# A change to a kernel

A Trainium2 kernel in raw Bass. Each change is traced through the code before it is run; then its result is given, and at the end why.

## The inputs

The reference program's inputs, by name, type and shape:

~~~text
x: float32 [8, 64, 512]
ctx_1024: float32 [8, 1601, 512]
mask_SxS2_ik0: int32 [64, 1601]
L0_xattn_Wq: float32 [512, 512]
L0_xattn_Wk: float32 [512, 512]
L0_xattn_Wv: float32 [512, 512]
L0_xattn_gru_wih: float32 [1536, 512]
L0_xattn_gru_whh: float32 [1536, 512]
L0_xattn_gru_bih: float32 [1536]
L0_xattn_gru_bhh: float32 [1536]
L0_xattn_slot_norm_w: float32 [512]
L0_xattn_input_norm_w: float32 [512]
L0_attn_ln_w: float32 [512]
L0_attn_ln_b: float32 [512]
L0_attn_A_log: float32 [512, 16]
L0_attn_B_mat: float32 [512, 16]
L0_attn_C_mat: float32 [512, 16]
L0_attn_D_vec: float32 [512]
L0_attn_out_w: float32 [512, 512]
L0_attn_out_b: float32 [512]
L0_attn_ln2_w: float32 [512]
L0_attn_ln2_b: float32 [512]
L0_attn_ffn1_w: float32 [2048, 512]
L0_attn_ffn1_b: float32 [2048]
L0_attn_ffn2_w: float32 [512, 2048]
L0_attn_ffn2_b: float32 [512]
L0_ffn_conv_w: float32 [512, 512, 3]
L0_ffn_conv_b: float32 [512]
L0_ffn_wqkv: float32 [1536, 512]
L0_ffn_bqkv: float32 [1536]
L0_ffn_wo: float32 [512, 512]
L0_ffn_bo: float32 [512]
L0_ffn_ln1_g: float32 [512]
L0_ffn_ln1_b: float32 [512]
L0_ffn_gate_w: float32 [512, 8]
L0_ffn_gate_b: float32 [8]
L0_ffn_w1: float32 [8, 512, 2048]
L0_ffn_b1: float32 [8, 2048]
L0_ffn_w2: float32 [8, 2048, 512]
L0_ffn_b2: float32 [8, 512]
L0_ffn_ln2_g: float32 [512]
L0_ffn_ln2_b: float32 [512]
L1_xattn_Wq: float32 [512, 512]
L1_xattn_bq: float32 [512]
L1_xattn_Wk: float32 [512, 512]
L1_xattn_bk: float32 [512]
L1_xattn_Wv: float32 [512, 512]
L1_xattn_bv: float32 [512]
L1_xattn_Wo: float32 [512, 512]
L1_xattn_bo: float32 [512]
L1_attn_Wq: float32 [512, 512]
L1_attn_bq: float32 [512]
L1_attn_Wk: float32 [512, 512]
L1_attn_bk: float32 [512]
L1_attn_Wv: float32 [512, 512]
L1_attn_bv: float32 [512]
L1_attn_Wo: float32 [512, 512]
L1_attn_bo: float32 [512]
L1_ffn_router_w: float32 [512, 8]
L1_ffn_w1: float32 [8, 512, 2048]
L1_ffn_w2: float32 [8, 2048, 512]
~~~

## The kernel

This version passes the check below. Parts that the changes do not touch are left out, as marked.

~~~python
import numpy as np
import concourse.bass as bass
from concourse import mybir
from contextlib import ExitStack, contextmanager
FP32, BF16, I32 = mybir.dt.float32, mybir.dt.bfloat16, mybir.dt.int32
ALU, ACT, AX = mybir.AluOpType, mybir.ActivationFunctionType, mybir.AxisListType
B, S, D = 8, 64, 512
T = B * S
P = 128
KC = D // P
M = 1601
MT = -(-M // P)
MP = MT * P
MLAST = M - (MT - 1) * P
HALF = [(0, 7), (7, MT - 7)]
H, HD = 16, 32
G = H // KC
E_, F = 8, 2048
FS = F // D
CAP = T // E_
N_STATE = 16
# ... lines 22 to 27 stand in the diff
SMALL += [f"s3.conv{k}" for k in range(3)] + ["s3.wq", "s3.wk", "s3.wv", "s3.wo"]
SMALL += ["s4.wq", "s4.wk", "s4.wv", "s4.wo", "s5.wq", "s5.wk", "s5.wv", "s5.wo"]
AT = {n: i for i, n in enumerate(SMALL)}
VECS = [("slot_w", 4), ("in_w", 4), ("bih", 12), ("bhh", 12), ("ln_w", 4), ("ln_b", 4), ("D", 4), ("out_b", 4),
        ("ln2_w", 4), ("ln2_b", 4), ("ffn1_b", 16), ("ffn2_b", 4), ("conv_b", 4), ("bqkv", 12), ("bo3", 4),
        ("ln1_g", 4), ("ln1_b", 4), ("ln2_g", 4), ("ln2b3", 4), ("b1", 16 * E_), ("b2", 4 * E_),
        ("bq4", 4), ("bk4", 4), ("bo4", 4), ("bq5", 4), ("bk5", 4), ("bo5", 4)]
VAT, _n = {}, 0
for _k, _w in VECS:
# ... lines 37 to 43 stand in the diff
    _n += _w
NROW = _n
SQ = ["ident", "ones_d", "ones", "blockmask", "causal", "earlier", "rot"]
class Marks:
    def __init__(self):
        self.at, self.per = {}, {}
class Steps:
    def __init__(self, sems, own_key, marks, new):
        self.sems, self.own_key, self.marks, self.new = sems, own_key, marks, new
        self.count, self.i, self.inside = {}, None, None
    def load(self, key, name=None, by=16):
        self.count[key] = self.count.get(key, 0) + by
# ... lines 56 to 63 stand in the diff
        key, n, loop = self.marks.at.get(name, (self.own_key, 1, None))
        per, reps = self.marks.per.get((loop, key), (0, 1))
        if loop is None:
            return self.sems[key], n
        if loop == self.inside:
            assert n - per * back >= 0, (name, n, per)
            return self.sems[key], n - per * back + self.i * per
        return self.sems[key], n + per * (reps - 1)
    def last(self, *names, back=0):
        last = {}
        for name in names:
            key, n, _ = self.marks.at.get(name, (self.own_key, 1, None))
            if n >= last.get(key, (0, None))[0]:
                last[key] = n, name
        return [self.done(name, back) for _, name in last.values()]
    def own(self):
        n = self.count.get(self.own_key, 0)
        if self.inside is not None:
            n = n + self.i * self.marks.per.get((self.inside, self.own_key), (0, 1))[0]
        return self.sems[self.own_key], n
    @contextmanager
    def loop(self, eng, name, reps):
        before = dict(self.count)
        with eng.Fori(0, reps) as i:
            self.i, self.inside = i, name
            yield i
        self.i, self.inside = None, None
        for key, n in list(self.count.items()):
            per = n - before.get(key, 0)
            if per:
                self.new.per[name, key] = (per, reps)
                self.count[key] = n + per * (reps - 1)
# ... lines 96 to 99 left out
def build(nc, marks, new, t, stages=(1, 2, 3, 4, 5, 6)):
    ctx = ExitStack()
    with ctx:
        def sb(name, shape, dt=FP32):
            return ctx.enter_context(nc.sbuf_tensor(name, shape, dt))
        X = sb("X", [P, KC, T])
        TS = [sb(f"T{k}", [P, KC, T]) for k in range(6)]
        ring = [sb(f"ring{s}", [P, KC, D]) for s in range(RING)]
        RA, RB, RC = (sb(n, [P, MT * D]) for n in ("RA", "RB", "RC"))
        n0 = HALF[0][1]
        CT = [RA[:, 0:KC * n0 * P].rearrange("p (c m) -> p c m", c=KC),
              RA[:, KC * n0 * P:KC * MP].rearrange("p (c m) -> p c m", c=KC)]
        CN = [RB[:, 0:n0 * D].rearrange("p (m d) -> p m d", d=D),
# ... lines 113 to 117 left out
        C = {n: sq[:, k, :] for k, n in enumerate(SQ)}
        vec = sb("vec", [P, NVEC])
# ... lines 120 to 122 left out
        RN = sb("RN", [P, B, MT])
        bsum = sb("bsum", [P, 12])
        inws = sb("inws", [P, 4])
        rstd = sb("rstd", [P, T])
        misc = sb("misc", [P, 512])
        idb = sb("idb", [P, P], BF16)
        PR = sb("PR", [P, MP])
        PTs = sb("PTs", [P, MT, P])
        maskneg = sb("maskneg", [P, MP], BF16)
        QB = sb("QB", [P, KC, P])
        PS = ctx.enter_context(nc.psum_tensor("PS", [P, 8, 512], FP32))
# ... lines 134 to 136 left out
        def row(name, n):
            return rows[:, RAT[name]:RAT[name] + n]
        sems = {n: ctx.enter_context(nc.semaphore(n)) for n in sem_names()}
        block = ctx.enter_context(nc.Block())
        def bank(k, n=512):
            return PS[:, k, 0:n]
# ... lines 143 to 150 left out
        for st in (4, 5):
# ... lines 152 to 155 left out
        slot, before, place = {}, {}, 0
        last = [None] * RING
# ... lines 158 to 172 left out
        bank_reader = {}
        def linear_pe(pe, at, tag, terms, banks, outs, after=()):
# ... lines 175 to 190 left out
        def linear_out(act, at, tag, banks, outs, op):
            for n, oc in enumerate(outs):
                act.wait_ge(*at.done(f"{tag}.{oc}"))
                op(bank(banks[n % len(banks)]), oc).then_inc(*at.step(f"{tag}.{oc}.out"))
        def norm_pe(pe, at, tag, x, after, centred=True):
# ... lines 196 to 211 left out
        def norm_act(act, at, tag, x, after=(), centred=True, xc=None):
# ... lines 213 to 215 left out
            act.activation(TS[5][:, :, :], xc[:, :, :], ACT.Square).then_inc(*at.step(f"{tag}.square"))
            act.wait_ge(*at.done(f"{tag}.eps"))
            act.activation(rstd[:, :], rstd[:, :], ACT.Sqrt).then_inc(*at.step(f"{tag}.root"))
        def norm_dve(dve, at, tag, x, y, eps, w=None, b=None, centred=True, xc=None):
            if centred:
                dve.wait_ge(*at.done(f"{tag}.mean"))
                dve.tensor_tensor(xc[:, :, :], x[:, :, :], bank(7).unsqueeze(1).broadcast_to([P, KC, T]),
                                      ALU.subtract).then_inc(*at.step(f"{tag}.centred"))
# ... lines 224 to 226 left out
            dve.tensor_scalar(rstd[:, :], bank(6), eps, None, ALU.add).then_inc(*at.step(f"{tag}.eps"))
            dve.wait_ge(*at.done(f"{tag}.root"))
            dve.reciprocal(rstd[:, :], rstd[:, :]).then_inc(*at.step())
            dve.wait_ge(*at.own())
            for c in range(KC):
                if w:
                    op = dve.scalar_tensor_tensor(out=y[:, c, :], in0=xc[:, c, :], scalar=v(w, c), in1=rstd[:, :],
                                                    op0=ALU.mult, op1=ALU.mult)
                else:
                    op = dve.tensor_tensor(y[:, c, :], xc[:, c, :], rstd[:, :], ALU.mult)
                op.then_inc(*at.step(f"{tag}.scaled"))
            if b:
                dve.wait_ge(*at.own())
                for c in range(KC):
                    dve.tensor_scalar(y[:, c, :], y[:, c, :], v(b, c), None, ALU.add).then_inc(*at.step())
# ... lines 242 to 270 stand in the diff
                p, L = f"s1.{it}", f"s1.{it}.loop"
# ... lines 272 to 327 stand in the diff
                linear_pe(pe, at, f"{p}.z", [(f"{p}.wih1", SN), (f"{p}.whh1", SL)], (0, 1, 2, 3), range(KC))
                linear_pe(pe, at, f"{p}.gx", [(f"{p}.wih2", SN)], (4, 5, 6, 7), range(KC))
                linear_pe(pe, at, f"{p}.gh", [(f"{p}.whh2", SL)], (0, 1, 2, 3), range(KC))
                if it < 2:
                    pe.wait_ge(*at.done(f"{p}.sl"))
        def s1_act(act, at):
            norm_act(act, at, "s1.ln", X, xc=SN)
# ... lines 335 to 371 stand in the diff
                    act.activation(ZG[:, c, :], bank(c), ACT.Sigmoid, bias=bsum[:, 4 + c:5 + c]).then_inc(*at.step(f"{p}.z.{c}.out"))
                for c in range(KC):
                    act.wait_ge(*at.done(f"{p}.pre.{c}"))
# ... lines 375 to 446 stand in the diff
                    dve.wait_ge(*at.own())
                    dve.tensor_tensor(SL[:, c, :], SL[:, c, :], UP[:, c, :], ALU.add).then_inc(*at.step(f"{p}.sl"))
            dve.wait_ge(*at.own())
            dve.tensor_tensor(X[:, :, :], X[:, :, :], SL[:, :, :], ALU.add).then_inc(*at.step("x1"))
        HB = [RB4[0], RB4[1]]
        def expert_pe(pe, at, tag, w, x, inloop):
            def hidden(s):
                pe.wait_ge(*at.done(w("a", s)))
                for oc in range(KC):
                    if s:
                        pe.wait_ge(*at.done(f"{tag}.h{s - 1}.{oc}.out"))
                    elif inloop:
                        pe.wait_ge(*at.done(f"{tag}.h3.{oc}.out", back=1))
# ... lines 460 to 464 left out
            def output(s):
                pe.wait_ge(*at.done(w("b", s)))
                for oc in range(KC):
                    if s == 0 and inloop:
                        pe.wait_ge(*at.done(f"{tag}.y{oc}.out", back=1))
# ... lines 470 to 486 left out
        def expert_act(act, at, tag, func, bias, inloop):
            for s in range(FS):
                if s >= 2:
                    act.wait_ge(*at.done(f"{tag}.Y{s - 2}"))
                elif inloop:
                    act.wait_ge(*at.done(f"{tag}.Y{s + 2}", back=1))
# ... lines 493 to 498 left out
        def s2_pool(pool, at):
            pool.wait_ge(*at.done("s2.decay"))
            pool.tensor_tensor(pw[:, 0], abc[:, 1], abc[:, 2], ALU.mult).then_inc(*at.step())
            for j in range(1, S):
                pool.wait_ge(*at.own())
                pool.tensor_tensor(pw[:, j], pw[:, j - 1], abc[:, 0], ALU.mult).then_inc(*at.step("s2.powers"))
# ... lines 505 to 526 left out
        def s2_dve(dve, at):
# ... lines 528 to 531 left out
            dve.tensor_reduce(kconv[:, :, :].rearrange("p c j -> p j c"), pw, AX.X, ALU.add).then_inc(*at.step())
            dve.wait_ge(*at.own())
            dve.tensor_tensor(kconv[:, :, 0:1], kconv[:, :, 0:1], vec[:, VAT["D"]:VAT["D"] + 4].unsqueeze(2), ALU.add).then_inc(*at.step())
# ... lines 535 to 575 left out
        def attn_pe(pe, at, tag, Q, V, ready):
            def scores(bp):
                pe.wait_ge(*at.done(f"{tag}.kb{bp}"))
                for g in range(KC):
                    if bp:
                        pe.wait_ge(*at.done(f"{tag}.masked{bp - 1}"))
                    elif bank_reader.get(g):
                        pe.wait_ge(*at.done(bank_reader[g]))
                    mm = pe.matmul(bank(g), Q[:, g, bp * P:(bp + 1) * P], KBD[bp % 2][:, g, :], start=True, stop=True)
                mm.then_inc(*at.step(f"{tag}.S{bp}"))
# ... lines 586 to 623 left out
        def attn_dve(dve, at, tag, O, mask):
            mx, sm = misc[:, 0:H], misc[:, 16:16 + H]
# ... lines 626 to 682 left out
        def gate_dve(dve, at, tag, bias):
            ps = PS[:, 0, 0:32].rearrange("p (a e) -> p a e", e=E_)
            bc = lambda a: a.unsqueeze(2).broadcast_to([P, 4, E_])
            dve.wait_ge(*at.done(f"{tag}.logits"))
            if bias:
                dve.tensor_tensor(ga, ps, row("gate_b", E_).unsqueeze(1).broadcast_to([P, 4, E_]), ALU.add).then_inc(*at.step(f"{tag}.logits.out"))
# ... lines 689 to 806 left out
        TG = [(k, min(4, MT - k)) for k in range(0, MT, 4)]
        SCALE = HD ** -0.5
        def s4_pool(pool, at):
            if 3 in stages:
                pool.wait_ge(*at.done("s3.x5"))
            with at.loop(pool, "s4.loop", B) as b:
                for h in (0, 1):
                    m0, mt = HALF[h]
# ... lines 815 to 817 left out
        def s4_pe(pe, at):
# ... lines 819 to 822 left out
            def keys_values(h):
                m0, mt = HALF[h]
# ... lines 825 to 852 left out
            def scores(p):
                g, a = p // 2, p % 2
                if p:
                    pe.wait_ge(*at.done(f"s4.exp{p - 1}"))
                else:
                    for due in at.last(*(f"s4.K{h}.{n}.out" for n in range(8) for h in (0, 1))):
                        pe.wait_ge(*due)
                    pe.wait_ge(*at.done("s4.qd"))
                for j in range(4):
                    pe.matmul(bank(j, MB), QD[:, g, a * P:(a + 1) * P], KT[:, g, j * MB:(j + 1) * MB], start=True, stop=False)
                    mm = pe.matmul(bank(j, MB), idb[:, :], maskneg[:, j * MB:(j + 1) * MB], start=False, stop=True)
                mm.then_inc(*at.step(f"s4.S{p}"))
# ... lines 865 to 900 left out
        def s4_act(act, at):
# ... lines 902 to 904 left out
            with at.loop(act, "s4.loop", B) as b:
                for h in (0, 1):
                    m0, mt = HALF[h]
# ... lines 908 to 913 left out
                for p in range(NP):
# ... lines 915 to 921 left out
                    for k in (0, 2):
                        m0, n = TG[k]
# ... lines 924 to 928 left out
        def s4_dve(dve, at):
# ... lines 930 to 940 left out
            with at.loop(dve, "s4.loop", B) as b:
# ... lines 942 to 945 left out
                for h in (0, 1):
                    m0, mt = HALF[h]
                    for j in range(mt):
                        dve.wait_ge(*at.done(f"s4.V{h}.{j}"))
                        dve.tensor_tensor(VT[:, m0 + j, :], bank(4 + (m0 + j) % 2), row("bv4", D), ALU.add).then_inc(*at.step(f"s4.V{h}.{j}.out"))
# ... lines 951 to 956 left out
                for p in range(NP):
                    mx, nm, sm = (misc[:, k + p % 2:k + 1 + p % 2] for k in (2, 4, 8))
# ... lines 959 to 962 left out
                    if p:
                        for k in (1, 3):
                            m0, n = TG[k]
# ... lines 966 to 977 left out
                for k in (1, 3):
                    m0, n = TG[k]
# ... lines 980 to 1151 left out
        def s6_dve(dve, at):
# ... lines 1153 to 1157 left out
            bc = lambda a: a.unsqueeze(2).broadcast_to([P, 4, E_])
            iota_e = row("iota_e", 32).rearrange("p (a e) -> p a e", e=E_)
            dve.wait_ge(*at.own())
            dve.tensor_reduce(gate6, ga, AX.X, ALU.max).then_inc(*at.step())
            dve.wait_ge(*at.own())
            dve.tensor_tensor(val, ga, bc(gate6), ALU.is_equal).then_inc(*at.step())
            dve.wait_ge(*at.own())
            dve.scalar_tensor_tensor(out=val, in0=val, scalar=-128.0, in1=iota_e, op0=ALU.mult, op1=ALU.add).then_inc(*at.step())
            dve.wait_ge(*at.own())
            dve.tensor_reduce(idx6, val, AX.X, ALU.min).then_inc(*at.step())
            dve.wait_ge(*at.own())
            dve.tensor_tensor(oh, val, bc(idx6), ALU.is_equal).then_inc(*at.step("s6.onehot"))
            dve.wait_ge(*at.done("s6.pos"))
            dve.tensor_tensor(val, PS[:, 1, 0:32].rearrange("p (a e) -> p a e", e=E_), oh, ALU.mult).then_inc(*at.step("s6.pos.out"))
            dve.wait_ge(*at.own())
            dve.tensor_reduce(pos6, val, AX.X, ALU.add).then_inc(*at.step())
            dve.wait_ge(*at.own())
            dve.tensor_scalar(over6, pos6, float(CAP), 16384.0, ALU.is_ge, ALU.mult).then_inc(*at.step())
            dve.tensor_scalar(slot6, idx6, float(CAP), 128.0 * CAP, ALU.mult, ALU.add).then_inc(*at.step())
            dve.wait_ge(*at.own())
            dve.tensor_tensor(slot6, slot6, pos6, ALU.add).then_inc(*at.step())
            dve.wait_ge(*at.own())
            dve.tensor_tensor(slot6, slot6, over6, ALU.add).then_inc(*at.step())
            dve.wait_ge(*at.own())
            for tt in range(4):
                dve.tensor_scalar(SEL[:, tt, :], row("iota_slot", D), slot6[:, tt:tt + 1], None, ALU.is_equal).then_inc(*at.step())
            dve.wait_ge(*at.own())
            for tt in range(4):
                dve.tensor_scalar(SELG[:, tt, :], SEL[:, tt, :], gate6[:, tt:tt + 1], None, ALU.mult).then_inc(*at.step("s6.sel"))
            for due in at.last(*(f"s6.ein{k}.out" for k in range(4))):
                dve.wait_ge(*due)
            with at.loop(dve, "s6.loop", E_ // 2) as j:
                for k in (0, 1):
                    q = f"s6.{k}"
                    dve.wait_ge(*at.done(f"{q}.h3", back=1))
                    dve.tensor_copy(EB[k], EIN[:, :, bass.ds(j * (2 * S) + k * S, S)]).then_inc(*at.step(f"{q}.eb"))
                for k in (0, 1):
                    q = f"s6.{k}"
                    for s in range(FS):
# ... lines 1197 to 1201 left out
                        else:
                            dve.wait_ge(*at.done(f"s6.1.y{s + 2}", back=1))
                        dve.tensor_copy(HT[s % 2], PS[:, 2 + s % 2, 0:KC * S].rearrange("p (c s) -> p c s", c=KC)).then_inc(*at.step(f"{q}.ht{s}.out"))
                    dve.wait_ge(*at.done(f"{q}.y3"))
                    dve.tensor_copy(YS[k * S:(k + 1) * S, j, :], PS[k * S:(k + 1) * S, 4 + k, :]).then_inc(*at.step(f"{q}.y.out"))
            for dc in range(KC):
                dve.wait_ge(*at.done(f"s6.out{dc}"))
                dve.tensor_tensor(X[:, dc, :], X[:, dc, :], bank(dc), ALU.add).then_inc(*at.step("x6"))
        @block.sync
        def _(sync):
            at = Steps(sems, "out_stored", marks, new)
            for dst, src, name in ((X[:, :, :], t["x"], "x"), (sq[:, :, :], t["squares"], "x"), (vec[:, :], t["vecs"], "consts"),
                                   (rows[:, :], t["rows"], "consts"), (gw[:, :, :, :], t["gates"], "consts"), (RC[:, 1600:1792].rearrange("p (a b) -> p a b", a=3), t["abc"], "consts")):
                sync.dma_start(dst, src).then_inc(*at.load("consts_loaded", name))
            at.same("abc", "consts"); at.same("x", "consts")
            for name, tile in order:
                if tile is not None:
                    if before[name]:
                        sync.wait_ge(*at.done(before[name] + ".used"))
                    sync.dma_start(ring[slot[name]][:, :, :], t["tiles"][tile]).then_inc(*at.load(f"weights_loaded{slot[name]}", name))
# ... lines 1222 to 1224 left out
                if name == "s3.moe":
                    with at.loop(sync, "s3.loop", E_) as i:
                        for k, x in enumerate(EXPERT):
                            prev = EXPERT[(k - RING) % 8]
                            sync.wait_ge(*at.done(f"{name}.{prev}.used", back=0 if k >= RING else 1))
                            sync.dma_start(ring[k % RING][:, :, :], t["experts3"][i, k]).then_inc(*at.load(f"weights_loaded{k % RING}", f"{name}.{x}"))
                else:
                    with at.loop(sync, "s6.loop", E_ // 2) as i:
                        for n in range(16):
                            prev = (n - RING) % 16
                            sync.wait_ge(*at.done(f"{name}.{prev // 8}.{EXPERT[prev % 8]}.used", back=0 if n >= RING else 1))
                            sync.dma_start(ring[n % RING][:, :, :], t["experts6"][i, n]).then_inc(*at.load(f"weights_loaded{n % RING}", f"{name}.{n // 8}.{EXPERT[n % 8]}"))
            sync.wait_ge(*at.done(f"x{max(stages)}"))
            sync.dma_start(t["out"], X[:, :, :]).then_inc(*at.load("out_stored", "stored"))
            sync.wait_ge(sems["out_stored"], 16)
        @block.gpsimd
        def _(pool):
            at = Steps(sems, "pool_done", marks, new)
            if 1 in stages:
                s1_pool(pool, at)
                pool.wait_ge(*at.done("x1"))
            pool.dma_start(PR[:, :].bitcast(I32), t["mask"]).then_inc(*at.load("mask_loaded", "mask"))
            for s, part in ((2, s2_pool), (3, s3_pool), (4, s4_pool), (5, s5_pool)):
                if s in stages:
                    part(pool, at)
        @block.scalar
        def _(act):
            at = Steps(sems, "scalar_done", marks, new)
            for s, part in ((1, s1_act), (2, s2_act), (3, s3_act), (4, s4_act), (5, s5_act), (6, s6_act)):
                if s in stages:
                    part(act, at)
        @block.tensor
# ... lines 1257 to 1262 stand in the diff
        @block.vector
# ... lines 1264 to 1270 stand in the diff
def _tiles(w, n=None):
    a, b = w.shape[0] // D, w.shape[1] // D
    return w.reshape(a, KC, P, b, D).transpose(0, 3, 2, 1, 4).reshape(a * b, P, KC, D)
def layout(i):
    f = lambda n: np.asarray(i[n])
    feat = lambda a: a.reshape(T, D).T.reshape(KC, P, T).transpose(1, 0, 2)
    ctx = np.zeros((B, MP, D), np.float32)
# ... lines 1278 to 1286 left out
    tiles += [f(f0 + "wqkv")[k * D:(k + 1) * D].T for k in range(3)] + [f(f0 + "wo").T]
    tiles += [f("L1_xattn_" + n) for n in ("Wq", "Wk", "Wv", "Wo")] + [f("L1_attn_" + n).T for n in ("Wq", "Wk", "Wv", "Wo")]
    experts = lambda w1, w2: np.stack([np.concatenate([(_tiles(w1[x]) if ab == "a" else _tiles(w2[x]))[int(s):int(s) + 1]
                                       for ab, s in ("a0", "a1", "b0", "a2", "b1", "a3", "b2", "b3")]) for x in range(E_)])
    src = dict(slot_w=g + "slot_norm_w", in_w=g + "input_norm_w", bih=g + "gru_bih", bhh=g + "gru_bhh", ln_w=a0 + "ln_w",
               ln_b=a0 + "ln_b", D=a0 + "D_vec", out_b=a0 + "out_b", ln2_w=a0 + "ln2_w", ln2_b=a0 + "ln2_b",
               ffn1_b=a0 + "ffn1_b", ffn2_b=a0 + "ffn2_b", conv_b=f0 + "conv_b", bqkv=f0 + "bqkv", bo3=f0 + "bo",
               ln1_g=f0 + "ln1_g", ln1_b=f0 + "ln1_b", ln2_g=f0 + "ln2_g", ln2b3=f0 + "ln2_b", b1=f0 + "b1", b2=f0 + "b2",
               bq4="L1_xattn_bq", bk4="L1_xattn_bk", bo4="L1_xattn_bo", bq5="L1_attn_bq", bk5="L1_attn_bk", bo5="L1_attn_bo")
# ... lines 1296 to 1302 stand in the diff
    same = (r[:, None] // S) == (r[None] // S)
    rot = np.zeros((P, P), np.float32)
    rot[r[1::2], r[::2]] = -1
    rot[r[::2], r[1::2]] = 1
    squares = np.stack([np.eye(P), np.full((P, P), 1 / D), np.ones((P, P)), np.where(same, 0, NEG),
                        np.where(same & (r[None] <= r[:, None]), 0, NEG), r[:, None] < r[None], rot]).astype(np.float32)
    ang = np.outer(np.arange(S, dtype=np.float32), (1.0 / np.float32(10000.0) ** (np.arange(0, HD, 2, dtype=np.float32) / HD)))
    ang = np.tile(ang[:, (r % HD) // 2].T, (1, B)).astype(np.float32)
# ... lines 1311 to 1337 left out
~~~

## The check

Each version is built for the chip and then run in the instruction-level simulator with its race detector on. The run must end, and the outputs must be finite and agree with the reference within bounds. A version can fail by a data race, a semaphore race, a deadlock, NaN or inf, wrong values, a read of memory that it has not written, or a refusal by the build. The simulator fills memory that was never written with NaN and refuses most reads of bytes that still belong to an earlier tile.

## Change 1, to the kernel above

~~~diff
--- before.py
+++ after.py
@@ -22,6 +22,7 @@
 RING = 4
 MB = MP // 4
 NEG = -1e30
+AHEAD = 100
 S1_TILES = ["wq", "wk", "wv"] + [f"{w}{g}" for g in range(3) for w in ("wih", "whh")]
 SMALL = [f"s1.{n}" for n in S1_TILES]
 SMALL += ["s2.out"] + [f"s2.{w}{j}" for j in range(FS) for w in ("ffn1_", "ffn2_")]
@@ -37,7 +38,7 @@
     VAT[_k] = _n
     _n += _w
 NVEC = _n
-ROWS = [("gate_b", 8), ("bv3", D), ("bv4", D), ("bv5", D), ("iota_slot", D), ("iota_e", 4 * E_)]
+ROWS = [("gate_b", 8), ("bv3", D), ("bv4", D), ("bv5", D), ("iota_slot", D), ("iota_e", 4 * E_), ("in_last", 1)]
 RAT, _n = {}, 0
 for _k, _w in ROWS:
     RAT[_k] = _n
@@ -56,8 +57,8 @@
         if name:
             self.new.at[name] = (key, self.count[key], self.inside)
         return self.sems[key], by
-    def step(self, name=None):
-        return self.load(self.own_key, name, 1)
+    def step(self, name=None, by=1):
+        return self.load(self.own_key, name, by)
     def same(self, name, other=None):
         self.new.at[name] = self.new.at[other] if other else (self.own_key, self.count[self.own_key], self.inside)
     def done(self, name, back=0):
@@ -242,29 +243,47 @@
             at.same(f"{tag}.done")
         SL, SN, UP, RG, ZG = TS[0], TS[1], TS[2], TS[3], TS[4]
         ss = PR[0:S, 0:MP]
-        st = PTs[:, 0:7, :].rearrange("p m k -> p (m k)")
-        ST = [st[:, 0:7 * S].rearrange("p (m k) -> p m k", k=S), st[:, 448:448 + 6 * S].rearrange("p (m k) -> p m k", k=S)]
-        AR = [RC[:, 0:7 * S].rearrange("p (m k) -> p m k", k=S), RC[:, 448:448 + 6 * S].rearrange("p (m k) -> p m k", k=S)]
-        UN = RC[0:S, 1024:1536]
-        stat = [misc[:, 0:8], misc[:, 8:16]]
-        ssq = misc[:, 16:16 + MT]
-        rden = misc[0:S, 32:33]
+        W1 = MT * S
+        ptf = PTs[:, :, :].rearrange("p m k -> p (m k)")
+        rgf = RG[:, :, :].rearrange("p c t -> p (c t)")
+        A_ = [ptf[:, u * W1:(u + 1) * W1].rearrange("p (m k) -> p m k", k=S) for u in (0, 1)]
+        AR = [rgf[:, u * W1:(u + 1) * W1].rearrange("p (m k) -> p m k", k=S) for u in (0, 1)]
+        UN = [RC[0:S, u * D:(u + 1) * D] for u in (0, 1)]
+        asum = [RC[:, 1024 + u * S:1088 + u * S] for u in (0, 1)]
+        stat = [[misc[:, 64 * u + 8 * k:64 * u + 8 * k + 8] for k in range(4)] for u in (0, 1)]
+        ssq = [misc[:, 128 + 16 * u:128 + 16 * u + MT] for u in (0, 1)]
+        rden = [misc[0:S, 160 + u:161 + u] for u in (0, 1)]
         sqs = TS[5][:, 0, :]
-        qb = QB[:, :, 0:S]
+        qb = [QB[:, :, u * S:(u + 1) * S] for u in (0, 1)]
+        SPLIT = MT - 4
+        CNB = RC[:, 1792:1792 + SPLIT * D].rearrange("p (m d) -> p m d", d=D)
+        cn_all = RB[:, 0:MT * D].rearrange("p (m d) -> p m d", d=D)
+        def cn(u, m):
+            if u == 0:
+                return cn_all[:, m, :]
+            return CNB[:, m, :] if m < SPLIT else ZG[:, m - SPLIT, :]
         def s1_pool(pool, at):
             for it in range(3):
                 L = f"s1.{it}.loop"
-                with at.loop(pool, L, B) as b:
-                    for h in (0, 1):
-                        m0, mt = HALF[h]
-                        pool.wait_ge(*at.done(f"{L}.S{h}", back=1))
+                if it:
+                    for due in at.last(*(f"s1.{it - 1}.z.{c}.out" for c in range(KC)), f"s1.{it - 1}.sl"):
+                        pool.wait_ge(*due)
+                with at.loop(pool, L, B // 2) as b:
+                    for u in (0, 1):
+                        for h in (0, 1):
+                            m0, mt = HALF[h]
+                            pool.wait_ge(*at.done(f"{L}.S{h}.{1 - u}", back=1 - u))
+                            pool.nop(nofuse=True)
+                            pool.dma_start(CT[h][:, :, :], t["ctxT"][b * 2 + u, :, :, m0 * P:(m0 + mt) * P])\
+                                .then_inc(*at.load(f"ctxT_loaded{h}", f"{L}.ct{h}.{u}"))
+                        pool.wait_ge(*at.done(f"{L}.U.{u}", back=1))
                         pool.nop(nofuse=True)
-                        pool.dma_start(CT[h][:, :, :], t["ctxT"][b, :, :, m0 * P:(m0 + mt) * P]).then_inc(*at.load(f"ctxT_loaded{h}", f"{L}.ct{h}"))
-                    for h in (0, 1):
-                        m0, mt = HALF[h]
-                        pool.wait_ge(*at.done(f"{L}.U", back=1))
-                        pool.nop(nofuse=True)
-                        pool.dma_start(CN[h][:, :, :], t["ctxN"][b, :, m0:m0 + mt, :]).then_inc(*at.load(f"ctxN_loaded{h}", f"{L}.cn{h}"))
+                        if u == 0:
+                            pool.dma_start(cn_all, t["ctxN"][b * 2]).then_inc(*at.load("ctxN_loaded0", f"{L}.cn.0"))
+                        else:
+                            pool.dma_start(CNB, t["ctxN"][b * 2 + 1, :, 0:SPLIT, :]).then_inc(*at.load("ctxN_loaded1"))
+                            pool.dma_start(ZG[:, :, :], t["ctxN"][b * 2 + 1, :, SPLIT:MT, :])\
+                                .then_inc(*at.load("ctxN_loaded1", f"{L}.cn.1"))
         def s1_pe(pe, at):
             norm_pe(pe, at, "s1.ln", X, ["x"])
             for it in range(3):
@@ -272,56 +291,72 @@
                 norm_pe(pe, at, f"{p}.rms", SL, [], centred=False)
                 linear_pe(pe, at, f"{p}.q", [(f"{p}.wq", SN)], (0, 1, 2, 3), range(KC), [f"{p}.rms.done"])
                 linear_pe(pe, at, f"{p}.qk", [(f"{p}.wk", UP)], (0, 1, 2, 3), range(KC), [f"{p}.q.{c}.out" for c in range(KC)])
-                with at.loop(pe, L, B) as b:
-                    for h in (0, 1):
-                        m0, mt = HALF[h]
-                        w = mt * S
-                        if h == 0:
-                            pe.wait_ge(*at.done(f"{L}.qb"))
-                            pe.wait_ge(*at.done(f"{p}.qk.3.out"))
-                        pe.wait_ge(*at.done(f"{L}.ct{h}"))
-                        pe.wait_ge(*at.done(f"{L}.S{h}.out", back=1))
-                        for j in (0, 1):
-                            for c in range(KC):
-                                mm = pe.matmul(PS[0:S, 2 * h + j, 0:w], qb[:, c, :], CT[h][:, c, j * w:(j + 1) * w],
-                                                  start=(c == 0), stop=(c == KC - 1))
-                        mm.then_inc(*at.step(f"{L}.S{h}"))
-                    for h in (0, 1):
-                        m0, mt = HALF[h]
-                        pe.wait_ge(*at.done(f"{L}.S{h}.out"))
-                        pe.wait_ge(*at.done(f"{L}.st{h}", back=1))
-                        pe.nop(nofuse=True)
-                        for j in range(mt):
-                            mm = pe.transpose(PS[:, 4 + h, j * S:(j + 1) * S], ss[:, (m0 + j) * P:(m0 + j + 1) * P],
-                                                 C["ident"][0:S, 0:S])
-                        mm.then_inc(*at.step(f"{L}.T{h}"))
-                    pe.wait_ge(*at.done(f"{L}.ut", back=1))
-                    for h in (0, 1):
-                        m0, mt = HALF[h]
-                        pe.wait_ge(*at.done(f"{L}.ar{h}"))
-                        pe.wait_ge(*at.done(f"{L}.cn{h}"))
-                        for j in range(mt):
-                            m = m0 + j
-                            k = P if m < MT - 1 else MLAST
-                            mm = pe.matmul(PS[0:S, 7, 0:1], ST[h][0:k, j, :], C["ones"][0:k, 0:1],
-                                              start=(m == 0), stop=(m == MT - 1))
-                        if h:
-                            mm.then_inc(*at.step(f"{L}.den"))
-                        else:
-                            pe.wait_ge(*at.done(f"{L}.un", back=1))
-                        for j in range(mt):
-                            m = m0 + j
-                            mm = pe.matmul(PS[0:S, 6, :], AR[h][:, j, :], CN[h][:, j, :],
-                                              start=(m == 0), stop=(m == MT - 1))
-                    mm.then_inc(*at.step(f"{L}.U"))
-                    pe.wait_ge(*at.done(f"{L}.un"))
+                def scores(u, h):
+                    m0, mt = HALF[h]
+                    w = mt * S
+                    if h == 0:
+                        pe.wait_ge(*at.done(f"{L}.qb.{u}"))
+                    pe.wait_ge(*at.done(f"{L}.ct{h}.{u}"))
+                    if u == 0:
+                        pe.wait_ge(*at.done(f"{p}.qk.3.out"))
+                    pe.wait_ge(*at.done(f"{L}.S{h}.{1 - u}.out", back=1 - u))
+                    for j in (0, 1):
+                        for c in range(KC):
+                            mm = pe.matmul(PS[0:S, 2 * h + j, 0:w], qb[u][:, c, :], CT[h][:, c, j * w:(j + 1) * w],
+                                           start=(c == 0), stop=(c == KC - 1))
+                    mm.then_inc(*at.step(f"{L}.S{h}.{u}"))
+                def transposes(u, h):
+                    m0, mt = HALF[h]
+                    pe.wait_ge(*at.done(f"{L}.S{h}.{u}.out"))
+                    if u:
+                        pe.wait_ge(*at.done(f"{L}.st{h}.0"))
+                    else:
+                        pe.wait_ge(*at.done(f"{L}.ut.{h}", back=1))
+                    pe.nop(nofuse=True)
+                    for j in range(mt):
+                        mm = pe.transpose(PS[:, 4 + h, j * S:(j + 1) * S], ss[:, (m0 + j) * P:(m0 + j + 1) * P],
+                                          C["ident"][0:S, 0:S])
+                    mm.then_inc(*at.step(f"{L}.T{h}.{u}"))
+                def updates(u, h):
+                    m0, mt = HALF[h]
+                    pe.wait_ge(*at.done(f"{L}.ar{h}.{u}"))
+                    if h == 0:
+                        pe.wait_ge(*at.done(f"{L}.cn.{u}"))
+                        pe.wait_ge(*at.done(f"{L}.un.{u}", back=1))
+                    for m in range(m0, m0 + mt):
+                        mm = pe.matmul(PS[0:S, 6 + u, :], AR[u][:, m, :], cn(u, m), start=(m == 0), stop=(m == MT - 1))
+                    if h:
+                        mm.then_inc(*at.step(f"{L}.U.{u}"))
+                def totals(u):
+                    pe.wait_ge(*at.done(f"{L}.asum.{u}"))
+                    pe.wait_ge(*at.done(f"{L}.st{u}.1"))
+                    pe.matmul(PS[0:S, 4 + u, 448:449], asum[u], C["ones"][:, 0:1], start=True, stop=True)\
+                        .then_inc(*at.step(f"{L}.den.{u}"))
+                def turn(u):
+                    pe.wait_ge(*at.done(f"{L}.un.{u}"))
                     pe.nop(nofuse=True)
                     for c in range(KC):
-                        mm = pe.transpose(PS[:, 7, 128 + c * S:128 + (c + 1) * S], UN[:, c * P:(c + 1) * P],
-                                             C["ident"][0:S, 0:S])
-                    mm.then_inc(*at.step(f"{L}.UT"))
-                bank_reader.update({k: f"{L}.S{k // 2}.out" for k in range(4)})
-                bank_reader.update({4: f"{L}.st0", 5: f"{L}.st1", 6: f"{L}.un", 7: f"{L}.ut"})
+                        mm = pe.transpose(PS[:, 4 + u, c * S:(c + 1) * S], UN[u][:, c * P:(c + 1) * P], C["ident"][0:S, 0:S])
+                    mm.then_inc(*at.step(f"{L}.UT.{u}"))
+                with at.loop(pe, L, B // 2) as b:
+                    scores(0, 0)
+                    scores(0, 1)
+                    transposes(0, 0)
+                    scores(1, 0)
+                    transposes(0, 1)
+                    scores(1, 1)
+                    transposes(1, 0)
+                    updates(0, 0)
+                    transposes(1, 1)
+                    updates(0, 1)
+                    totals(0)
+                    updates(1, 0)
+                    turn(0)
+                    totals(1)
+                    updates(1, 1)
+                    turn(1)
+                bank_reader.update({k: f"{L}.S{k // 2}.1.out" for k in range(4)})
+                bank_reader.update({4: f"{L}.ut.0", 5: f"{L}.ut.1", 6: f"{L}.un.0", 7: f"{L}.un.1"})
                 linear_pe(pe, at, f"{p}.v", [(f"{p}.wv", UP)], (0, 1, 2, 3), range(KC), [f"{p}.utw"])
                 vout = [f"{p}.v.{c}.out" for c in range(KC)]
                 linear_pe(pe, at, f"{p}.r", [(f"{p}.wih0", SN), (f"{p}.whh0", SL)], (0, 1, 2, 3), range(KC), vout)
@@ -335,37 +370,56 @@
             for it in range(3):
                 p, L = f"s1.{it}", f"s1.{it}.loop"
                 norm_act(act, at, f"{p}.rms", SL, ["s1.ln.done"] if it == 0 else [f"s1.{it - 1}.sl"], centred=False)
-                linear_out(act, at, f"{p}.q", (0, 1, 2, 3), range(KC), lambda ps, c: act.activation(UP[:, c, :], ps, ACT.Copy))
+                linear_out(act, at, f"{p}.q", (0, 1, 2, 3), range(KC),
+                           lambda ps, c: act.activation(UP[:, c, :], ps, ACT.Copy))
                 if it == 0:
                     act.wait_ge(*at.done("s1.inws"))
-                linear_out(act, at, f"{p}.qk", (0, 1, 2, 3), range(KC), lambda ps, c: act.activation(SN[:, c, :], ps, ACT.Copy, scale=inws[:, c:c + 1]))
-                with at.loop(act, L, B) as b:
+                linear_out(act, at, f"{p}.qk", (0, 1, 2, 3), range(KC),
+                           lambda ps, c: act.activation(SN[:, c, :], ps, ACT.Copy, scale=inws[:, c:c + 1]))
+                def squares(u):
+                    act.wait_ge(*at.done(f"{L}.cn.{u}"))
+                    for m in range(MT):
+                        act.wait_ge(*at.own())
+                        act.activation(sqs, cn(u, m), ACT.Square, accum_out=ssq[u][:, m:m + 1]).then_inc(*at.step(f"{L}.ssq.{u}"))
+                    act.wait_ge(*at.done(f"{L}.msq.{u}"))
+                    act.activation(ssq[u], ssq[u], ACT.Sqrt).then_inc(*at.step(f"{L}.rms.{u}"))
+                def scores_out(u, h):
+                    m0, mt = HALF[h]
+                    w = mt * S
+                    act.wait_ge(*at.done(f"{L}.S{h}.{u}"))
+                    act.wait_ge(*at.done(f"{L}.T{h}.{1 - u}", back=1 - u))
+                    act.activation(ss[:, m0 * P:(m0 + mt) * P].rearrange("p (a m) -> p a m", a=2),
+                                   PS[0:S, 2 * h:2 * h + 2, 0:w], ACT.Copy).then_inc(*at.step(f"{L}.S{h}.{u}.out"))
+                def exps(u, h):
+                    m0, mt = HALF[h]
+                    x = A_[u][:, m0:m0 + mt, :]
+                    act.wait_ge(*at.done(f"{L}.sub{h}.{u}"))
+                    act.activation(x, x, ACT.Exp).then_inc(*at.step(f"{L}.exp{h}.{u}"))
+                def updates_out(b, u):
+                    act.wait_ge(*at.done(f"{L}.UT.{u}"))
+                    act.activation(UP[:, :, bass.ds(b * (2 * S) + u * S, S)],
+                                   PS[:, 4 + u, 0:KC * S].rearrange("p (c k) -> p c k", c=KC), ACT.Copy)\
+                        .then_inc(*at.step(f"{L}.ut.{u}"))
+                with at.loop(act, L, B // 2) as b:
                     if it == 0:
-                        for h in (0, 1):
-                            m0, mt = HALF[h]
-                            act.wait_ge(*at.done(f"{L}.cn{h}"))
-                            for j in range(mt):
-                                act.wait_ge(*at.own())
-                                act.activation(sqs, CN[h][:, j, :], ACT.Square, accum_out=ssq[:, m0 + j:m0 + j + 1]).then_inc(*at.step(f"{L}.ssq"))
-                        act.wait_ge(*at.done(f"{L}.msq"))
-                        act.activation(ssq, ssq, ACT.Sqrt).then_inc(*at.step(f"{L}.rms"))
-                    for h in (0, 1):
-                        m0, mt = HALF[h]
-                        w = mt * S
-                        act.wait_ge(*at.done(f"{L}.S{h}"))
-                        act.wait_ge(*at.done(f"{L}.T{h}", back=1))
-                        act.activation(ss[:, m0 * P:(m0 + mt) * P].rearrange("p (a m) -> p a m", a=2),
-                                           PS[0:S, 2 * h:2 * h + 2, 0:w], ACT.Copy).then_inc(*at.step(f"{L}.S{h}.out"))
-                    for h in (0, 1):
-                        act.wait_ge(*at.done(f"{L}.sub{h}"))
-                        act.activation(ST[h], ST[h], ACT.Exp).then_inc(*at.step(f"{L}.exp{h}"))
-                    act.wait_ge(*at.done(f"{L}.UT"))
-                    act.activation(UP[:, :, bass.ds(b * S, S)],
-                                       PS[:, 7, 128:128 + KC * S].rearrange("p (c k) -> p c k", c=KC), ACT.Copy).then_inc(*at.step(f"{L}.ut"))
-                linear_out(act, at, f"{p}.v", (0, 1, 2, 3), range(KC), lambda ps, c: act.activation(SN[:, c, :], ps, ACT.Copy))
+                        squares(0)
+                    scores_out(0, 0)
+                    scores_out(0, 1)
+                    if it == 0:
+                        squares(1)
+                    exps(0, 0)
+                    scores_out(1, 0)
+                    exps(0, 1)
+                    scores_out(1, 1)
+                    exps(1, 0)
+                    exps(1, 1)
+                    updates_out(b, 0)
+                    updates_out(b, 1)
+                linear_out(act, at, f"{p}.v", (0, 1, 2, 3), range(KC),
+                           lambda ps, c: act.activation(SN[:, c, :], ps, ACT.Copy))
                 for c in range(KC):
-                    for due in at.last(f"{p}.r.{c}", "s1.bsum"):
-                        act.wait_ge(*due)
+                    act.wait_ge(*at.done(f"{p}.r.{c}"))
+                    act.wait_ge(*at.done("s1.bsum"))
                     act.activation(RG[:, c, :], bank(c), ACT.Sigmoid, bias=bsum[:, c:c + 1]).then_inc(*at.step(f"{p}.r.{c}.out"))
                 for c in range(KC):
                     act.wait_ge(*at.done(f"{p}.z.{c}"))
@@ -375,72 +429,99 @@
                     act.activation(UP[:, c, :], UP[:, c, :], ACT.Tanh, bias=v("bih", 8 + c)).then_inc(*at.step(f"{p}.n.{c}"))
         def s1_dve(dve, at):
             dve.wait_ge(*at.done("consts"))
-            dve.tensor_tensor(bsum[:, :], vec[:, VAT["bih"]:VAT["bih"] + 12], vec[:, VAT["bhh"]:VAT["bhh"] + 12], ALU.add).then_inc(*at.step("s1.bsum"))
-            dve.tensor_scalar(inws[:, :], vec[:, VAT["in_w"]:VAT["in_w"] + 4], D ** -0.5, None, ALU.mult).then_inc(*at.step("s1.inws"))
+            dve.tensor_tensor(bsum[:, :], vec[:, VAT["bih"]:VAT["bih"] + 12], vec[:, VAT["bhh"]:VAT["bhh"] + 12], ALU.add)\
+                .then_inc(*at.step("s1.bsum"))
+            dve.tensor_scalar(inws[:, :], vec[:, VAT["in_w"]:VAT["in_w"] + 4], D ** -0.5, None, ALU.mult)\
+                .then_inc(*at.step("s1.inws"))
             norm_dve(dve, at, "s1.ln", X, SL, 1e-5, xc=SN)
             for it in range(3):
                 p, L = f"s1.{it}", f"s1.{it}.loop"
                 norm_dve(dve, at, f"{p}.rms", SL, SN, 1e-6, w="slot_w", centred=False)
                 for c in range(KC):
                     dve.wait_ge(*at.done(f"{p}.qk.{c}.out"))
-                with at.loop(dve, L, B) as b:
-                    dve.wait_ge(*at.done(f"{L}.S1", back=1))
-                    dve.tensor_copy(qb, SN[:, :, bass.ds(b * S, S)]).then_inc(*at.step(f"{L}.qb"))
-                    rn = RN[:, b, :]
+                def slots(b, u):
+                    dve.wait_ge(*at.done(f"{L}.S1.{u}", back=1))
+                    dve.tensor_copy(qb[u], SN[:, :, bass.ds(b * (2 * S) + u * S, S)]).then_inc(*at.step(f"{L}.qb.{u}"))
+                def inverse_rms(b, u):
+                    dve.wait_ge(*at.done(f"{L}.ssq.{u}"))
+                    dve.tensor_scalar(ssq[u], ssq[u], 1.0 / D, 1e-6, ALU.mult, ALU.add).then_inc(*at.step(f"{L}.msq.{u}"))
+                    dve.wait_ge(*at.done(f"{L}.rms.{u}"))
+                    dve.reciprocal(RN[:, b * 2 + u, :], ssq[u]).then_inc(*at.step(f"{L}.rinv.{u}"))
+                    dve.wait_ge(*at.own())
+                def spread(a, mt):
+                    return a.unsqueeze(2).broadcast_to([P, mt, S])
+                def shifted(b, u, h):
+                    m0, mt = HALF[h]
+                    x, mx = A_[u][:, m0:m0 + mt, :], stat[u][h][:, 0:mt]
+                    dve.wait_ge(*at.done(f"{L}.T{h}.{u}"))
+                    dve.wait_ge(*at.done(f"{L}.den.{u}", back=1))
+                    dve.tensor_tensor(x, PS[:, 4 + h, 0:mt * S].rearrange("p (m k) -> p m k", k=S),
+                                      spread(RN[:, b * 2 + u, m0:m0 + mt], mt), ALU.mult).then_inc(*at.step(f"{L}.st{h}.{u}"))
+                    dve.wait_ge(*at.own())
+                    dve.tensor_reduce(mx, x, AX.X, ALU.max).then_inc(*at.step())
+                    dve.wait_ge(*at.own())
+                    dve.tensor_tensor(x, x, spread(mx, mt), ALU.subtract).then_inc(*at.step(f"{L}.sub{h}.{u}"))
+                def weights(b, u, h):
+                    m0, mt = HALF[h]
+                    x, sm = A_[u][:, m0:m0 + mt, :], stat[u][2 + h][:, 0:mt]
+                    dve.wait_ge(*at.done(f"{L}.exp{h}.{u}"))
+                    dve.tensor_reduce(sm, x, AX.X, ALU.add).then_inc(*at.step())
+                    dve.wait_ge(*at.own())
+                    dve.reciprocal(sm, sm).then_inc(*at.step())
+                    dve.wait_ge(*at.own())
+                    if h:
+                        dve.tensor_tensor(sm[:, mt - 1:mt], sm[:, mt - 1:mt], row("in_last", 1), ALU.mult).then_inc(*at.step())
+                        dve.wait_ge(*at.own())
+                    dve.tensor_tensor(x, x, spread(sm, mt), ALU.mult).then_inc(*at.step())
+                    dve.wait_ge(*at.own())
+                    dve.wait_ge(*at.done(f"{L}.U.{u}", back=1))
+                    dve.tensor_tensor(AR[u][:, m0:m0 + mt, :], x, spread(RN[:, b * 2 + u, m0:m0 + mt], mt), ALU.mult)\
+                        .then_inc(*at.step(f"{L}.ar{h}.{u}"))
+                    if h:
+                        dve.tensor_reduce(asum[u], A_[u].rearrange("p m k -> p k m"), AX.X, ALU.add)\
+                            .then_inc(*at.step(f"{L}.asum.{u}"))
+                def normalise(u):
+                    dve.wait_ge(*at.done(f"{L}.den.{u}"))
+                    dve.tensor_scalar(rden[u], PS[0:S, 4 + u, 448:449], 1e-6, None, ALU.add).then_inc(*at.step())
+                    dve.wait_ge(*at.own())
+                    dve.reciprocal(rden[u], rden[u]).then_inc(*at.step())
+                    dve.wait_ge(*at.own())
+                    dve.wait_ge(*at.done(f"{L}.U.{u}"))
+                    dve.wait_ge(*at.done(f"{L}.UT.{u}", back=1))
+                    dve.tensor_scalar(UN[u], PS[0:S, 6 + u, :], rden[u], None, ALU.mult).then_inc(*at.step(f"{L}.un.{u}"))
+                with at.loop(dve, L, B // 2) as b:
+                    slots(b, 0)
+                    slots(b, 1)
                     if it == 0:
-                        dve.wait_ge(*at.done(f"{L}.ssq"))
-                        dve.tensor_scalar(ssq, ssq, 1.0 / D, 1e-6, ALU.mult, ALU.add).then_inc(*at.step(f"{L}.msq"))
-                        dve.wait_ge(*at.done(f"{L}.rms"))
-                        dve.reciprocal(rn, ssq).then_inc(*at.step(f"{L}.rinv"))
-                        dve.wait_ge(*at.own())
-                    for h in (0, 1):
-                        m0, mt = HALF[h]
-                        r = rn[:, m0:m0 + mt].unsqueeze(2).broadcast_to([P, mt, S])
-                        mx, sm = stat[h][:, 0:mt], misc[:, 40 + 8 * h:40 + 8 * h + mt]
-                        bc = lambda a: a.unsqueeze(2).broadcast_to([P, mt, S])
-                        dve.wait_ge(*at.done(f"{L}.T{h}"))
-                        dve.wait_ge(*at.done(f"{L}.U", back=1))
-                        dve.tensor_tensor(ST[h], PS[:, 4 + h, 0:mt * S].rearrange("p (m k) -> p m k", k=S), r, ALU.mult).then_inc(*at.step(f"{L}.st{h}"))
-                        dve.wait_ge(*at.own())
-                        dve.tensor_reduce(mx, ST[h], AX.X, ALU.max).then_inc(*at.step())
-                        dve.wait_ge(*at.own())
-                        dve.tensor_tensor(ST[h], ST[h], bc(mx), ALU.subtract).then_inc(*at.step(f"{L}.sub{h}"))
-                    for h in (0, 1):
-                        m0, mt = HALF[h]
-                        r = rn[:, m0:m0 + mt].unsqueeze(2).broadcast_to([P, mt, S])
-                        sm = misc[:, 40 + 8 * h:40 + 8 * h + mt]
-                        bc = lambda a: a.unsqueeze(2).broadcast_to([P, mt, S])
-                        dve.wait_ge(*at.done(f"{L}.exp{h}"))
-                        dve.tensor_reduce(sm, ST[h], AX.X, ALU.add).then_inc(*at.step())
-                        dve.wait_ge(*at.own())
-                        dve.reciprocal(sm, sm).then_inc(*at.step())
-                        dve.wait_ge(*at.own())
-                        dve.tensor_tensor(ST[h], ST[h], bc(sm), ALU.mult).then_inc(*at.step())
-                        dve.wait_ge(*at.own())
-                        dve.tensor_tensor(AR[h], ST[h], r, ALU.mult).then_inc(*at.step(f"{L}.ar{h}"))
-                    dve.wait_ge(*at.done(f"{L}.den"))
-                    dve.tensor_scalar(rden, PS[0:S, 7, 0:1], 1e-6, None, ALU.add).then_inc(*at.step())
-                    dve.wait_ge(*at.own())
-                    dve.reciprocal(rden, rden).then_inc(*at.step())
-                    dve.wait_ge(*at.own())
-                    dve.wait_ge(*at.done(f"{L}.U"))
-                    dve.wait_ge(*at.done(f"{L}.UT", back=1))
-                    dve.tensor_scalar(UN, PS[0:S, 6, :], rden, None, ALU.mult).then_inc(*at.step(f"{L}.un"))
-                dve.wait_ge(*at.done(f"{L}.ut"))
+                        inverse_rms(b, 0)
+                    shifted(b, 0, 0)
+                    shifted(b, 0, 1)
+                    weights(b, 0, 0)
+                    weights(b, 0, 1)
+                    if it == 0:
+                        inverse_rms(b, 1)
+                    shifted(b, 1, 0)
+                    shifted(b, 1, 1)
+                    weights(b, 1, 0)
+                    normalise(0)
+                    weights(b, 1, 1)
+                    normalise(1)
+                dve.wait_ge(*at.done(f"{L}.ut.1"))
                 for c in range(KC):
                     dve.tensor_scalar(UP[:, c, :], UP[:, c, :], v("in_w", c), None, ALU.mult).then_inc(*at.step(f"{p}.utw"))
                 for c in range(KC):
-                    for due in at.last(f"{p}.gh.{c}", f"{p}.r.{c}.out"):
-                        dve.wait_ge(*due)
+                    dve.wait_ge(*at.done(f"{p}.gh.{c}"))
+                    dve.wait_ge(*at.done(f"{p}.r.{c}.out"))
                     dve.scalar_tensor_tensor(out=UP[:, c, :], in0=bank(c), scalar=v("bhh", 8 + c), in1=RG[:, c, :],
-                                                 op0=ALU.add, op1=ALU.mult).then_inc(*at.step(f"{p}.gh.{c}.out"))
+                                             op0=ALU.add, op1=ALU.mult).then_inc(*at.step(f"{p}.gh.{c}.out"))
                     dve.wait_ge(*at.own())
                     dve.wait_ge(*at.done(f"{p}.gx.{c}"))
                     dve.tensor_tensor(UP[:, c, :], UP[:, c, :], bank(4 + c), ALU.add).then_inc(*at.step(f"{p}.pre.{c}"))
                     at.same(f"{p}.gx.{c}.out", f"{p}.pre.{c}")
                 for c in range(KC):
-                    for due in at.last(f"{p}.n.{c}", f"{p}.z.{c}.out", f"{p}.gh.3"):
-                        dve.wait_ge(*due)
+                    dve.wait_ge(*at.done(f"{p}.n.{c}"))
+                    dve.wait_ge(*at.done(f"{p}.z.{c}.out"))
+                    dve.wait_ge(*at.done(f"{p}.gh.3"))
                     dve.tensor_tensor(SL[:, c, :], SL[:, c, :], UP[:, c, :], ALU.subtract).then_inc(*at.step())
                     dve.wait_ge(*at.own())
                     dve.tensor_tensor(SL[:, c, :], SL[:, c, :], ZG[:, c, :], ALU.mult).then_inc(*at.step())
@@ -1257,6 +1338,8 @@
         def _(pe):
             at = Steps(sems, "tensor_done", marks, new)
             bank_reader.clear()
+            pe.wait_ge(*at.done("x"))
+            pe.matmul(bank(7, 1), C["ident"], C["ident"][:, 0:1], start=True, stop=True).then_inc(*at.step(by=AHEAD))
             for s, part in ((1, s1_pe), (2, s2_pe), (3, s3_pe), (4, s4_pe), (5, s5_pe), (6, s6_pe)):
                 if s in stages:
                     part(pe, at)
@@ -1264,7 +1347,7 @@
         def _(dve):
             at = Steps(sems, "vector_done", marks, new)
             dve.wait_ge(*at.done("x"))
-            dve.tensor_copy(idb[:, :], C["ident"]).then_inc(*at.step("idb"))
+            dve.tensor_copy(idb[:, :], C["ident"]).then_inc(*at.step("idb", AHEAD))
             for s, part in ((1, s1_dve), (2, s2_dve), (3, s3_dve), (4, s4_dve), (5, s5_dve), (6, s6_dve)):
                 if s in stages:
                     part(dve, at)
@@ -1296,7 +1379,8 @@
     vecs = np.concatenate([f(src[n]).reshape(-1, P).T for n, _ in VECS], axis=1)
     rep = lambda a: np.broadcast_to(a, (P, a.shape[-1]))
     rows = np.concatenate([rep(f(f0 + "gate_b")), rep(f(f0 + "bqkv")[2 * D:]), rep(f("L1_xattn_bv")), rep(f("L1_attn_bv")),
-                           rep(np.arange(D, dtype=np.float32)), rep(np.tile(np.arange(E_, dtype=np.float32), 4))], axis=1)
+                           rep(np.arange(D, dtype=np.float32)), rep(np.tile(np.arange(E_, dtype=np.float32), 4)),
+                           (np.arange(P)[:, None] < MLAST).astype(np.float32)], axis=1)
     gates = np.stack([f(f0 + "gate_w").reshape(KC, P, E_), f("L1_ffn_router_w").reshape(KC, P, E_)]).transpose(2, 0, 1, 3)
     abc = np.stack([f(a0 + n).reshape(KC, P, N_STATE) for n in ("A_log", "B_mat", "C_mat")]).transpose(2, 0, 1, 3).reshape(P, 3, -1)
     r = np.arange(P)
~~~

### Trace

1. The hunks, in order.
- `AHEAD = 100` is a new constant.
- `ROWS` gains `("in_last", 1)`, so `NROW` grows by 1.
- `step` takes `by`.
- Stage 1 buffers: `A_` in PTs, `AR` in RG, `UN` and `asum` in RC, `stat`/`ssq`/`rden` in misc, `qb` in QB, and second context copy `CNB` in RC plus ZG.
- `s1_pool`: 4 trips of two batches, with semaphores ctxT_loaded0/1 and ctxN_loaded0/1.
- `s1_pe`: banks 0-3 scores, 4-5 transposes, totals and turned updates, 6-7 updates.
- `s1_act`: `squares`, `scores_out`, `exps`, `updates_out`, in a new order.
- `s1_dve`: `slots`, `inverse_rms`, `shifted`, `weights`, `normalise`; some `at.last` waits become separate waits.
- A PE matmul into bank 7 and the `idb` copy each add 100 to their semaphore.
- `layout` adds the `in_last` column.

2. Sizes. MT = 13, MLAST = 1601 - 1536 = 65, HALF = (0,7),(7,6), W1 = 832. `A_` ends at 1664, exactly PTs' 13*128. `AR` ends at 1664 of RG's 2048. In RC, `UN` covers 0:1024, `asum` 1024:1152, abc 1600:1792, and `CNB` 1792:6400 with SPLIT = 9, inside 6656. ZG holds the last 4 blocks of 512. In misc, `stat` covers 0:32 and 64:96, `ssq` 128:141 and 144:157, and `rden` 160 and 161. Nothing overlaps. The only printed growth is one float in rows.

3. `in_last`: who writes it? `layout` appends `(np.arange(P)[:, None] < MLAST)` as the last column, matching its place in `ROWS`. It arrives under "consts", on which `s1_dve` waits first. Closed.

4. `AHEAD`: the PE matmul waits for "x", which `at.same("x", "consts")` makes the full six loads, so ident is present. Its output goes to bank 7, fp32. The +100 keeps `assert n - per * back >= 0` satisfied: PE has per = 4+4+2+2+2 = 14. ACT gets no such offset. With it = 0 its per is 28+4+4+2 = 38, and the printed steps before the loop are square, root, square, root, 4 of q and 4 of qk, at least 12. The lowest name used with back=1 is `S0.1.out` at position 32, so 12+32-38 = 6, which is not negative. The Trainium skill's overview gives compute increments as 1; whether 100 is refused is not shown by the printed lines, so this stays a small doubt.

5. Pool. `ct0.0` waits for `S0.1` back=1, `ct0.1` for `S0.0` of this trip, so CT is reused only after its reader. `ctxN_loaded1` gets two DMAs, 32 per trip, and `cn.1` names the total of 32, so the wait needs both in full. The DMA skill page warns about two in-flight DMAs on one semaphore when an intermediate count is awaited; only the full total is awaited here. Refill waits for `U.1`, which depends on `ar.1`, which in it = 0 depends on `ssq.1` through `rinv`. ACT's reads are therefore covered. ZG across iterations: Pool waits for `z.{c}.out` and `sl` of it - 1, the latter coming after DVE's last read of ZG. Closed.

6. PE banks. `transposes(1,h)` waits for `st{h}.0` and `transposes(0,h)` for `ut.{h}` back=1. `totals(u)` writes bank 4+u after `st{u}.1`. `turn(u)` waits for `un.u`, which follows DVE's read of column 448. Column 448 lies past the 7*64 transposed columns. Banks 6 and 7 wait for `un.{u}` back=1. On trip 0 banks 0-3 are covered by `qk.3.out`. No PSUM clash appears.

7. ACT against DVE, it = 0, trip 0. Let A0 and D0 be their counts at loop entry. ACT issues:
- `squares(0)`: 13 squares, then a wait for `msq.0`, then Sqrt, reaching A0+14.
- `scores_out(0, 0)` and `scores_out(0, 1)`, reaching A0+16.
- `squares(1)`: 13 squares to A0+29, then `act.wait_ge(*at.done(f"{L}.msq.{u}"))` with u = 1.
- Only after that `exps(0, 0)`, which would set A0+31.

8. DVE on the same trip:
- `slots` twice: D0+2.
- `inverse_rms(b, 0)`: `msq.0` = D0+3, which needs `ssq.0` = A0+13, available. `rinv.0` = D0+4, after `rms.0` = A0+14.
- `shifted(b, 0, 0)`: D0+5..7; `shifted(b, 0, 1)`: D0+8..10.
- `weights(b, 0, 0)`: 4 steps, D0+11..14, opening with `dve.wait_ge(*at.done(f"{L}.exp{h}.{u}"))`, i.e. `exp0.0` = A0+31.
- `weights(b, 0, 1)`: 6 steps, D0+15..20.
- `inverse_rms(b, 1)`: `msq.1` = D0+21.

9. Can both waits be met? ACT holds at A0+29 for D0+21. DVE holds at D0+10 for A0+31. ACT reaches A0+30 only with its Sqrt, behind the `msq.1` wait, and A0+31 only with `exps(0, 0)`. DVE reaches D0+21 only after `weights(b, 0, 0)` and `weights(b, 0, 1)`. Each engine runs its own stream in order (PSUM page: ScalarE and VectorE queues are strict FIFO), so neither later instruction can slip ahead.

10. Could an earlier increment lift either count? Is `msq.1` possibly a back=1 wait, loose on the first trip? No: it is `at.done` with back=0, inside the same loop, giving n + i*per = D0+21 at i = 0. `exp0.0` is likewise back=0. `step` adds 1 for every instruction in the loop, and `AHEAD` was counted before it in both the increment and the mark, so it shifts both sides alike. No other engine raises `scalar_done` or `vector_done` in the printed lines.

11. Did everything before that point proceed? `T0.0` needs `S0.0.out`, and `T1.0` needs `S1.0.out`; both were issued by ACT before `squares(1)`, so DVE reaches the `exp0.0` wait. `cn.1` needs only Pool's DMAs, whose back=1 waits fall below the loop-entry counts, and `ct0.1`/`ct1.1` ahead of them need `S0.0` and `S1.0`, both free. ACT therefore reaches the `msq.1` wait. PE goes on through `scores(1, 0)` and `transposes(0, 1)`, issues `scores(1, 1)`, then stops at `S0.1.out`, which sits behind ACT's stall.

12. For it = 1 and 2 `squares` and `inverse_rms` are skipped, and the order `exps(0,0)`, `scores_out(1,0)`, `exps(0,1)`, `scores_out(1,1)` fits DVE and PE. The cycle exists only in it = 0, which comes first.

13. Weighing. The buffer and bank reuse traced above closes. The ACT/DVE cycle is independent of timing and occurs on the first trip of the first loop, before any output is stored. The increment of 100 is only a doubt. The expected outcome is a hang, with ACT waiting for `msq.1` and DVE for `exp0.0`.

Verdict before the run: it deadlocks (chance of passing: 2 in 100).

### Result

The version deadlocked.

~~~text
DeadlockException: Deadlock detected!
simulate(): machine quiescent with 7 timeline(s) still parked — deadlock:
  Core 0: DVE waits for ACT, ACT waits for DVE.
  The program has branches, so an instruction said to be still to come may never run.
  Core 0: DVE is stuck at I-5678 (TensorReduce, kernel.py:468): scalar_done (Sem101) is 41 and must be >= 43. ACT I-826 (Activation, kernel.py:383) adds 1 on each pass of its loop, and ACT is stuck in that loop at I-957; 308 more instructions would add to it.
  Core 0: ACT is stuck at I-957 (Activation, kernel.py:385): vector_done (Sem102) is 125 and must be >= 136. DVE I-5601 (TensorCopy, kernel.py:444) adds 1 on each pass of its loop, and DVE is stuck in that loop at I-5678; 813 more instructions would add to it.
  Core 0: PE is stuck at I-2208 (RegisterAlu, just before kernel.py:317): scalar_done (Sem101) is 41 and must be >= 44. ACT I-826 (Activation, kernel.py:383) adds 1 on each pass of its loop, and ACT is stuck in that loop at I-957; 308 more instructions would add to it.
  Core 0: SP is stuck at I-67 (DMACopy, kernel.py:1302): tensor_done (Sem100) is 117 and must be >= 171. PE I-2138 (Matmult, kernel.py:305) adds 1 on each pass of its loop, and PE is stuck in that loop at I-2208; 416 more instructions would add to it.
  Core 0: PL is stuck at I-409 (EventSemaphore, just before kernel.py:282): tensor_done (Sem100) is 117 and must be >= 120. PE I-2138 (Matmult, kernel.py:305) adds 1 on each pass of its loop, and PE is stuck in that loop at I-2208; 416 more instructions would add to it.
~~~

## Trying a fix

Step 9 found this cycle. ACT holds at 41 = A0+29 for `msq.1`, which is 136 = D0+21; DVE holds at 125 = D0+10 for `exp0.0`, which is 43 = A0+31. PE, SP and PL wait behind them. `inverse_rms(b, 1)` must precede `weights(b, 0, 0)`.

~~~diff
--- before.py
+++ after.py
@@ -497,8 +497,8 @@
                     shifted(b, 0, 0)
                     shifted(b, 0, 1)
+                    if it == 0:
+                        inverse_rms(b, 1)
                     weights(b, 0, 0)
                     weights(b, 0, 1)
-                    if it == 0:
-                        inverse_rms(b, 1)
                     shifted(b, 1, 0)
                     shifted(b, 1, 1)
~~~

DVE now awaits `ssq.1` at D0+10, which ACT reaches without any exp, and raises `msq.1` as D0+11. ACT then finishes its Sqrt and issues `exps(0, 0)`. The two engines' orders agree in every trip, and the 44 DVE steps per trip are unchanged. `RN` and `ssq` keep their waits. The remaining risk is a fault after the first trip, hidden so far, in left-out lines or in later reuse of the moved buffers. Chance of passing: 85 in 100.

The patched version passed the check.

The pass confirms that the reordered `inverse_rms(b, 1)` cures the cycle; no chip ran the patched version. The change's interleaving stays. In `it == 0` batch 0's `weights` wait behind batch 1's `squares`, as ACT's unchanged order, with `squares(1)` before `exps(0, 0)`, already required. The cause's "must precede" holds only while ACT keeps its order: reordering ACT could break the cycle too. The forecast's "44 DVE steps per trip" is true of `it == 0`; later rounds have 40. No other printed place has the same slip.

## Why change 1 failed

The deciding rule is in-order issue per engine, which the Trainium skill's PSUM page states as strict FIFO for ScalarE and VectorE: a wait holds back every later instruction of its own engine, including one that the other engine needs. Before the change each trip handled one batch, and `msq` and `rms` were finished on both engines before the first `exp`, so the orders agreed. A chip would hang too, by the same order of instructions.

The trace in hindsight. The trace's forecast of a hang was right. Steps 7 to 10 decided it, and their distances are those of the message. Step 11 also holds: the count that PE awaits is `S0.1.out` at 12 + 32, and its 117 is six steps past an entry at 111. Step 4's count of at least 12 is exactly 12.

Step 4's doubt about an increment of 100 is settled for the build and simulator, which ran with it. The patched version keeps both increments. Whether a chip accepts them was not tried.

To carry over. When two batches are interleaved across engines that wait for each other, write out each engine's order with semaphore counts for the first trip, including work that only the first round does, and check that no wait precedes the step its producer needs.
